# A change to a kernel

A Trainium2 kernel in Tile. Each change is traced through the code before it is run; then its result is given, and at the end why.

## The inputs

From the reference program:

~~~python
kernel_name = 'mk_flamingo_gated_d2_seqx_r4_4d8f2a'
~~~

The reference program's inputs, by name, type and shape:

~~~text
x: float32 [8, 256, 256]
ctx_1024: float32 [8, 256, 256]
g_xattn: float32 [2]
g_ffn: float32 [2]
L0_xattn_Wq: float32 [256, 256]
L0_xattn_bq: float32 [256]
L0_xattn_Wk: float32 [256, 256]
L0_xattn_bk: float32 [256]
L0_xattn_Wv: float32 [256, 256]
L0_xattn_bv: float32 [256]
L0_xattn_Wo: float32 [256, 256]
L0_xattn_bo: float32 [256]
L0_ffn_slot_init: float32 [64, 256]
L0_ffn_slot_scale: float32 [64, 1]
L0_ffn_w1: float32 [128, 512]
L0_ffn_b1: float32 [128]
L0_ffn_w2: float32 [64, 128]
L0_ffn_b2: float32 [64]
L0_ffn_gru_wih: float32 [768, 256]
L0_ffn_gru_whh: float32 [768, 256]
L0_ffn_gru_bih: float32 [768]
L0_ffn_gru_bhh: float32 [768]
L0_ffn_wv: float32 [256, 256]
L0_ffn_bv: float32 [256]
L0_ffn_wo: float32 [256, 256]
L0_ffn_bo: float32 [256]
L0_ffn_tau: float32 [1]
L1_xattn_gamma_media: float32 [256]
L1_xattn_beta_media: float32 [256]
L1_xattn_gamma_lat: float32 [256]
L1_xattn_beta_lat: float32 [256]
L1_xattn_Wq: float32 [256, 1024]
L1_xattn_bq: float32 [1024]
L1_xattn_Wkv: float32 [256, 2048]
L1_xattn_bkv: float32 [2048]
L1_xattn_Wo: float32 [1024, 256]
L1_xattn_bo: float32 [256]
L1_ffn_clip_x: float32 [1]
L1_ffn_clip_down: float32 [1]
L1_ffn_w_gate: float32 [704, 256]
L1_ffn_w_up: float32 [704, 256]
L1_ffn_w_down: float32 [256, 704]
~~~

## The kernel

This version passes the check below. Parts that the changes do not touch are left out, as marked.

~~~python
from collections import deque
from contextlib import ExitStack
import concourse.bass as bass
import concourse.tile as tile
from concourse import mybir
from concourse.masks import make_identity
from concourse._compat import with_exitstack
F32 = mybir.dt.float32
F32R = mybir.dt.float32r
BF16 = mybir.dt.bfloat16
I8 = mybir.dt.int8
AF = mybir.ActivationFunctionType
ALU = mybir.AluOpType
AX = mybir.AxisListType
PSUM = bass.MemoryType.PSUM
DRAM = bass.MemoryType.DRAM
P = 128
B, S, D = 8, 256, 256
EPS = 1e-5
H0, DK0 = 16, 16
HG = 4
NG = H0 // HG
NROW = 4 * DK0
NSLOT = 64
H1, DH1 = 8, 128
INNER = H1 * DH1
NKEY = 2 * S
NI = 704
IC = 6
IL = NI - (IC - 1) * P
NB = 4
QMAX = 127.0
WARM = (14, 8, 15, 9)
SLOT_SETS = ((0,), (1,), (2, 3), (4, 5), (6, 7))
class Queue:
    def __init__(self):
        self.work = deque()
        self.credit = 0.0
    def add(self, pieces):
        self.work.extend(pieces)
    def spend(self, amount):
        self.credit += amount
        while self.work and self.credit > 0:
            cost, go = self.work.popleft()
            self.credit -= cost
            go()
    def until(self, mark):
        while any(go is mark for _, go in self.work):
            cost, go = self.work.popleft()
            self.credit -= cost
            go()
    def share(self, n, due):
        total, most = 0.0, 0.0
        for cost, go in self.work:
            total += cost
            if go in due:
                most = max(most, (total - self.credit) / max(1, due[go] - n))
        return most or total
    def drain(self):
        while self.work:
            self.work.popleft()[1]()
def merge(a, b, lead, every):
    out, b = [], deque(b)
    for n, piece in enumerate(a):
        out.append(piece)
        if n >= lead and (n - lead) % every == 0 and b:
            out.append(b.popleft())
    return out + list(b)
@with_exitstack
def flamingo_kernel(ctx: ExitStack, tc: tile.TileContext, a: dict, out: bass.AP):
    nc = tc.nc
    V, A, G, T = nc.vector, nc.scalar, nc.gpsimd, nc.tensor
    keep = ctx.enter_context(tc.tile_pool(name="keep", bufs=1))
    small = ctx.enter_context(tc.tile_pool(name="small", bufs=3))
    dram = ctx.enter_context(tc.tile_pool(name="dram", bufs=2, space=DRAM))
    banks = ExitStack()
    psum = banks.enter_context(tc.tile_pool(name="psum", bufs=4, space=PSUM))
    BANKS = {"m": 4, "z": 3, "s": 1}
    def bank(tag, dtype=F32):
        return psum.tile([P, 512], dtype, tag=tag, name=f"bank_{tag}", bufs=BANKS[tag])
    x_in = a["x"].rearrange("b (t p) d -> b p t d", p=P)
    c_in = a["ctx_1024"].rearrange("b (t p) d -> b p t d", p=P)
    xs, cs = [], []
    for b in range(B):
        xs.append(keep.tile([P, 2, D], F32, tag=f"x{b}", name=f"x{b}"))
        cs.append(keep.tile([P, 2, D], F32, tag=f"c{b}", name=f"c{b}"))
    def load_tokens(b, queue):
        queue.dma_start(out=xs[b], in_=x_in[b])
        queue.dma_start(out=cs[b], in_=c_in[b])
    def rows(pool, tag, ap, n, queue):
        t = pool.tile([P, n], F32, tag=tag, name=tag)
        queue.dma_start(out=t, in_=ap.partition_broadcast(P))
        return t
    def column(pool, tag, ap, n):
        t = pool.tile([P, n], F32, tag=tag, name=tag)
        nc.sync.dma_start(out=t, in_=ap.rearrange("(c p) -> p c", p=P))
        return t
    def weight(pool, tag, ap, n, bufs=1):
        t = pool.tile([P, ap.shape[0] // P, n], F32, tag=tag, name=tag, bufs=bufs)
        nc.sync.dma_start(out=t, in_=ap.rearrange("(c p) n -> p c n", p=P))
        return t
    left1 = ExitStack()
    w1 = left1.enter_context(tc.tile_pool(name="w1", bufs=1))
    w1kv = w1.tile([P, 2, 2 * INNER], F32, tag="w1kv", name="w1kv")
    w1q = w1.tile([P, 2, INNER], F32, tag="w1q", name="w1q")
    prep_cm = tc.tile_pool(name="prep", bufs=1)
    pp_ = prep_cm.__enter__()
    right0 = ExitStack()
    w0 = right0.enter_context(tc.tile_pool(name="w0", bufs=1, side="right"))
    at0 = right0.enter_context(tc.tile_pool(name="at0", bufs=2, side="right"))
    own = {"xn": xs[5], "xnT": cs[5], "q": xs[6], "k": cs[6], "oT": xs[7], "o": cs[7]}
    wk_n, wq_n = xs[4], cs[4]
    wk, wq = (w0.tile([P, 2, D], F32, tag=n, name=n) for n in ("wk", "wq"))
    bk_n, bq_n = (pp_.tile([P, 2], F32, tag=n, name=n) for n in ("bkn", "bqn"))
    bk, bq = (w0.tile([P, 2], F32, tag=n, name=n) for n in ("bk", "bq"))
# ... lines 116 to 125 left out
    def load_by_place():
        for m in range(2):
            for t, name in ((bk, "L0_xattn_bk"), (bq, "L0_xattn_bq")):
                bias = a[name].rearrange("(h e) -> e h", e=DK0)
                nc.sync.dma_start(out=t[:, m : m + 1], in_=bias[m * 8 : (m + 1) * 8, :])
    def by_place():
        for t, n in ((wk, wk_n), (wq, wq_n)):
            A.copy(t.rearrange("p c (e h) -> p c e h", e=DK0), n.rearrange("p c (h e) -> p c e h", e=DK0))
        G.tensor_scalar(bq4, bq, DK0**-0.5, None, ALU.mult)
    ident = keep.tile([P, P], F32, tag="ident", name="ident")
    make_identity(nc, ident)
    pick = w0.tile([2 * HG, HG], F32, tag="pick", name="pick")
    V.tensor_tensor(pick, ident[: 2 * HG, :HG], ident[: 2 * HG, HG : 2 * HG], ALU.add)
    def operand_pairs(pool, n):
        pairs = []
        for i in range(n):
            q = pool.tile([NROW + 2 * HG, HG, S], F32R, tag=f"qs{i}", name=f"qs{i}")
            k = pool.tile([NROW + 2 * HG, HG, S], F32R, tag=f"ks{i}", name=f"ks{i}")
            V.tensor_copy(k[NROW:, :, :], pick[:, :, None].to_broadcast([2 * HG, HG, S]))
            pairs.append((q, k))
        return pairs
    pairs_a, pairs_b = operand_pairs(pp_, 2), operand_pairs(w0, 2)
    zero = pp_.tile([P, 1], F32, tag="zero", name="zero")
# ... lines 149 to 151 left out
    for which, width, first, second in (("q", 160, 2, 3), ("k", 144, 1, 3)):
        t = pp_.tile([P, 4, width], F32R, tag=f"spread{which}", name=f"spread{which}")
        G.tensor_copy(t, zero[:, :, None].to_broadcast([P, 4, width]))
        for at in (first, second):
# ... lines 156 to 159 left out
    ident_b = keep.tile([P, P], BF16, tag="identb", name="ident_b")
    V.tensor_copy(ident_b, ident)
    ones = keep.tile([P, P], F32, tag="ones", name="ones")
    G.memset(ones, 1.0)
    mhalf = keep.tile([P, 2], F32, tag="mhalf", name="mhalf")
    G.memset(mhalf, -0.5)
    scal = keep.tile([P, 7], F32, tag="scal", name="scal")
    clip = keep.tile([P, 2], F32, tag="clip", name="clip")
    gate = keep.tile([P, 4], F32, tag="gate", name="gate")
    tau = keep.tile([P, 1], F32, tag="tau", name="tau")
    itau = keep.tile([P, 1], F32, tag="itau", name="itau")
    g_x0, g_x1, g_f0, g_f1 = gate[:, 0:1], gate[:, 1:2], gate[:, 2:3], gate[:, 3:4]
    amax = keep.tile([P, B], F32, tag="amax", name="amax")
    powers = []
    def ln_stats(src, name):
        st = small.tile([P, 2, 6], F32, tag=f"st{name}", name="st")
        mv = small.tile([P, 2, 2], F32, tag=f"mv{name}", name="mv")
        for i in range(2):
            V.bn_stats(st[:, i, :], src[:, i, :])
            V.bn_aggr(mv[:, i, :], st[:, i, :])
        rstd = small.tile([P, 2], F32, tag=f"rs{name}", name="rstd")
        V.tensor_scalar(rstd, mv[:, :, 1], EPS, None, ALU.add)
        powers.append(G.tensor_tensor(rstd, rstd, mhalf, ALU.pow).ins)
        return mv, rstd
    def ln_apply(dst, src, mv, scale):
        for i in range(2):
            V.tensor_scalar(
                dst[:, i, 0:D], src[:, i, :], mv[:, i, 0:1], scale[:, i : i + 1], ALU.subtract, ALU.mult
            )
    def transpose_pair(src, tag):
        pt = bank(tag).rearrange("p (c t) -> p c t", c=2)
        for c in range(2):
            for t in range(2):
                T.transpose(pt[:, c, t * P : (t + 1) * P], src[:, t, c * P : (c + 1) * P], ident)
        return pt
    def add_bias(b, row):
        return [G.tensor_tensor(xs[b][:, t, :], xs[b][:, t, :], row, ALU.add) for t in range(2)][-1]
    gbo_a, gbo_f, gbo_b = (keep.tile([P, D], F32, tag=n, name=n) for n in ("gboa", "gbof", "gbob"))
    def load_scalars():
        for at, n, name in (
            (0, 2, "g_xattn"),
            (2, 2, "g_ffn"),
            (4, 1, "L0_ffn_tau"),
            (5, 1, "L1_ffn_clip_x"),
            (6, 1, "L1_ffn_clip_down"),
        ):
            nc.sync.dma_start(out=scal[:, at : at + n], in_=a[name].partition_broadcast(P))
        for row, name in ((gbo_a, "L0_xattn_bo"), (gbo_f, "L0_ffn_bo"), (gbo_b, "L1_xattn_bo")):
            nc.sync.dma_start(out=row, in_=a[name].partition_broadcast(P))
    def gates():
        A.activation(gate, scal[:, 0:4], AF.Tanh)
        A.activation(clip, scal[:, 5:7], AF.Sigmoid)
        A.activation(tau, scal[:, 4:5], AF.Abs)
        V.tensor_scalar(tau, tau, 0.1, None, ALU.add)
        V.reciprocal(itau, tau)
        for row, g in ((gbo_a, g_x0), (gbo_f, g_f0), (gbo_b, g_x1)):
            G.tensor_scalar(row, row, g, None, ALU.mult)
    w1T = w0.tile([P, 4, P], F32, tag="w1T", name="w1T")
    w2T = w0.tile([P, NSLOT], F32, tag="w2T", name="w2T")
    wihT = w0.tile([P, 2, 3 * D], F32, tag="wihT", name="wihT")
    wvT = w0.tile([P, 2, D], F32, tag="wvT", name="wvT")
    woT = w0.tile([P, 2, D], F32, tag="woT", name="woT")
    slots = w0.tile([P, D], F32, tag="slots", name="slots")
    b1c = w0.tile([P, 1], F32, tag="b1c", name="b1c")
    b2s = w0.tile([P, NSLOT], F32, tag="b2s", name="b2s")
    bvc = w0.tile([P, 2], F32, tag="bvc", name="bvc")
    gh = w0.tile([P, 3 * D], F32, tag="gh", name="gh")
    bihn = w0.tile([P, D], F32, tag="bihn", name="bihn")
    whhT = pp_.tile([P, 2, 3 * D], F32, tag="whhT", name="whhT", bufs=1)
    slotsT = pp_.tile([P, 2, P], F32, tag="slotsT", name="slotsT", bufs=1)
# ... lines 230 to 233 left out
        for at in (first, first + 2 * D)
    )
    stage += [xs[3], cs[3]]
    def turn_weight(dst, src, rn):
        loads, turns = [], []
        for r in range(0, rn, 2):
            st = {}
            def load(r=r, st=st):
                st["n"] = stage.popleft()
                nc.sync.dma_start(
                    out=st["n"], in_=src[r * P : (r + 2) * P, :].rearrange("(r p) d -> p r d", p=P)
                )
            def turn(r=r, st=st):
                A.copy(dst[:, :, r * P : (r + 2) * P], transpose_pair(st["n"], "s"))
# ... lines 248 to 250 left out
    def prepare_slots():
        st = {}
        def load_slots():
            st["s"] = pp_.tile([P, 1], F32, tag="sscale", name="sscale")
# ... lines 255 to 260 left out
            st["w2"] = pp_.tile([NSLOT, P], F32, tag="w2n", name="w2n")
# ... lines 262 to 265 left out
        def turn_slots():
            V.tensor_scalar(slots, slots, st["s"], None, ALU.mult)
            V.tensor_scalar(b2s, b2s, itau, None, ALU.mult)
            pt = bank("s")
            for c in range(2):
                T.transpose(pt[:, c * P : (c + 1) * P], slots[:, c * P : (c + 1) * P], ident)
            T.transpose(pt[:, 2 * P : 2 * P + NSLOT], st["w2"], ident[:NSLOT, :NSLOT])
            A.copy(slotsT, pt[:, : 2 * P].rearrange("p (c s) -> p c s", c=2))
            A.copy(w2T, pt[:, 2 * P : 2 * P + NSLOT])
        def turn_w1():
            pt = bank("s")
            for c in range(4):
                T.transpose(pt[:, c * P : (c + 1) * P], st["w1"][:, c * P : (c + 1) * P], ident)
            A.copy(w1T, pt.rearrange("p (c h) -> p c h", c=4))
            st["m"] = pp_.tile([P, 2], F32, tag="smean", name="smean")
            V.tensor_reduce(st["m"], slotsT[:, :, :NSLOT], AX.X, ALU.add)
            V.tensor_scalar(st["m"], st["m"], 1.0 / NSLOT, None, ALU.mult)
        def bias1():
            pb = bank("s")
            for c in range(2):
                T.matmul(pb[:, 0:1], w1T[:, 2 + c, :], st["m"][:, c : c + 1], start=c == 0, stop=c == 1)
            V.tensor_tensor(b1c, pb[:, 0:1], st["b1"], ALU.add)
# ... lines 288 to 290 left out
        def load():
            st["ih"] = stage.popleft().rearrange("p c d -> p (c d)")
            nc.sync.dma_start(out=st["ih"], in_=a["L0_ffn_gru_bih"][: 2 * D].partition_broadcast(P))
            nc.sync.dma_start(out=bihn, in_=a["L0_ffn_gru_bih"][2 * D :].partition_broadcast(P))
            nc.sync.dma_start(out=gh, in_=a["L0_ffn_gru_bhh"].partition_broadcast(P))
        def go():
            G.tensor_tensor(gh[:, : 2 * D], gh[:, : 2 * D], st["ih"], ALU.add)
            for at, n in ((0, 512), (512, 256)):
                pg = bank("s")
                for c in range(2):
                    T.matmul(
                        pg[:, :n], slotsT[:, c, :], whhT[:, c, at : at + n], start=c == 0, stop=c == 1
                    )
                V.tensor_tensor(gh[:, at : at + n], pg[:, :n], gh[:, at : at + n], ALU.add)
# ... lines 305 to 333 left out
    bq4 = w0.tile([P, 2], F32, tag="bq4", name="bq4")
    bq4_n = pp_.tile([P, 2], F32, tag="bq4n", name="bq4n")
    G.tensor_scalar(bq4_n, bq_n, DK0**-0.5, None, ALU.mult)
    def values_tile(pool):
        v = pool.tile([P, 2, H0, 2 * DK0], F32, tag="ve", name="ve")
        G.memset(v[:, :, :, DK0:], 1.0)
        return v
    places = {"a": (pp_, pairs_a, values_tile(pp_)), "b": (at0, pairs_b, values_tile(w0))}
    xn1 = w0.tile([P, 4, D + 1], F32, tag="xn1", name="xn1")
    G.memset(xn1[:, :, D : D + 1], 1.0)
    class Batch0:
        def __init__(self, b):
            self.b = b
            self.s = "a" if b == 0 else "b"
            self.pool, self.pairs, self.ve = places[self.s]
            self.e, self.nm, self.o = {}, {}, None
        def bank(self):
            return bank("m" if self.b == 0 else "z")
        def tmp(self, dtype=F32, name="t"):
            if self.b == 0:
                return own[name]
            return self.pool.tile([P, 2, S], dtype, tag="t", name=name, bufs=4)
        def halves(self, name):
            if self.b > 1:
                return self.tmp(F32R, "hi"), self.tmp(F32R, "lo")
            return (
                pp_.tile([P, 2, S], F32R, tag=f"{i}{name}{self.b}", name=f"{i}{name}") for i in ("hi", "lo")
            )
        def turned(self, src):
            return transpose_pair(src, "m" if self.b == 0 else "z")
        def split(self, name, full):
            hi, lo = self.halves(name)
            V.tensor_copy(hi, full)
            eng = V if self.b < 2 else G
            eng.tensor_tensor(lo, full, hi.bitcast(F32), ALU.subtract)
            if self.b < 2:
                return hi, lo
            name += self.s
            d = dram.tile([2, D, S], F32, tag=f"d{name}", name=f"d{name}")
            for i, x in enumerate((hi, lo)):
                nc.sync.dma_start(out=d[i].rearrange("(m p) t -> p m t", p=P), in_=x.bitcast(F32))
            return d.rearrange("i (e h) t -> i e h t", e=DK0)
        def norm(self):
            b = self.b
            self.xn = self.tmp(name="xn")
            mv, rstd = ln_stats(xs[b], "a" + self.s)
            ln_apply(self.xn, xs[b], mv, rstd)
            if b > 1:
                add_bias(b, gbo_a)
        def turn_c(self):
            self.cT = self.pool.tile([P, 2, S], F32, tag="cT", name="cT", bufs=1)
            A.copy(self.cT, self.turned(cs[self.b]))
        def turn_x(self):
            self.xnT = self.tmp(name="xnT")
            self.turned_x = V.tensor_copy(self.xnT, self.turned(self.xn)).ins
        def project(self, w, src):
            pp = self.bank().rearrange("p (m t) -> p m t", m=2)
            for m in range(2):
                for c in range(2):
                    T.matmul(
                        pp[:, m, :],
                        w[:, c, m * P : (m + 1) * P],
                        src[:, c, :],
                        start=c == 0,
                        stop=c == 1,
                    )
            return pp
        def query(self):
            w, bias = (wq_n, bq4_n) if self.b < 2 else (wq, bq4)
            pp = self.project(w, self.xnT)
            q = self.tmp(name="q")
            for m in range(2):
                A.activation(q[:, m, :], pp[:, m, :], AF.Identity, bias=bias[:, m : m + 1], scale=DK0**-0.5)
            self.dq = self.split("q", q)
        def key(self):
            w, bias = (wk_n, bk_n) if self.b < 2 else (wk, bk)
            pp = self.project(w, self.cT)
            k = self.tmp(name="k")
            for m in range(2):
                A.activation(k[:, m, :], pp[:, m, :], AF.Identity, bias=bias[:, m : m + 1])
            self.dk = self.split("k", k)
# ... lines 415 to 466 left out
        def scores(self, g, qc):
            q, k = self.pairs[g % 2]
            if qc == 0:
                self.nm[g] = small.tile([P, 2, 2 * HG], F32R, tag=f"nm0{self.s}", name="nm0")
            full = small.tile([P, HG], F32, tag=f"nf0{self.s}", name="nf0")
# ... lines 472 to 481 left out
            V.tensor_tensor(self.nm[g][:, qc, HG:], full, hi.bitcast(F32), ALU.subtract)
        def maxima(self, g):
            q = self.pairs[g % 2][0]
            pt = self.bank()
            for qc in range(2):
                T.transpose(pt[: 2 * HG, qc * P : (qc + 1) * P], self.nm[g][:, qc, :].bitcast(F32), ident)
            A.copy(q[NROW:, :, :], pt[: 2 * HG, None, :S].to_broadcast([2 * HG, HG, S]))
        def exps(self, g, half):
            q, k = self.pairs[g % 2]
            e = self.pool.tile([P, 2, 2, S], F32, tag="e", name="e", bufs=2)
            for i in range(2):
                j = 2 * half + i
                ps = self.bank().rearrange("p (c t) -> p c t", c=2)
                for kc in range(2):
                    T.matmul(
                        ps[:, kc, :], k[:, j, kc * P : (kc + 1) * P], q[:, j, :], start=True, stop=True
                    )
                A.activation(e[:, i, :, :], ps, AF.Exp)
            self.e[half] = e
        def sums(self, g):
# ... lines 502 to 513 left out
            self.oS = self.pool.tile([P, S], F32, tag="oS", name="oS", bufs=1)
            A.copy(self.oS, po)
        def divide(self, g):
            if g == 0:
                self.o = self.tmp(name="o") if self.b == 0 else at0.tile([P, 2, D], F32, tag="o", name="o", bufs=1)
# ... lines 519 to 522 left out
            rs = small.tile([P, 2, HG], F32, tag=f"rs0{self.s}", name="rs0")
# ... lines 524 to 531 left out
        def turn_o(self):
            self.oT = self.tmp(name="oT")
            A.copy(self.oT, self.turned(self.o))
# ... lines 535 to 547 left out
    def layer0():
        bs = [Batch0(b) for b in range(B)]
        out = [[] for _ in range(B)]
        def piece(cost, obj, name, *args):
            return (cost, lambda: getattr(obj, name)(*args))
        def head(me, groups):
            return [
                piece(0.0, me, "norm"),
                piece(0.5, me, "turn_c"),
                piece(1.8, me, "key"),
                piece(0.5, me, "turn_x"),
                piece(1.8, me, "query"),
            ] + [piece(0.0, me, "stack", g) for g in groups]
        def maxima(me, g):
            return [piece(0.5, me, "scores", g, qc) for qc in range(2)] + [piece(0.1, me, "maxima", g)]
        for b in range(2):
# ... lines 564 to 597 left out
    class Slots:
        def __init__(self, batches):
            self.batches = batches
            self.n = len(batches)
            self.r = self.n * NSLOT
            self.done = lambda: None
        def norm(self, i):
            b = self.batches[i]
            half = xn1[:, 2 * i : 2 * i + 2, :]
            ln_apply(half, xs[b], *ln_stats(xs[b], "b"))
            add_bias(b, gbo_f)
        def wide(self, name):
            return at0.tile([P, 2 * S], F32, tag="wide", name=name, bufs=2)
# ... lines 611 to 623 left out
        def choose(self):
            n = 2 * self.n
            pl = bank("s")[:, : n * NSLOT].rearrange("p (t s) -> p t s", t=n)
            for t in range(n):
                T.matmul(pl[:, t, :], self.hT[:, t * P : (t + 1) * P], w2T, start=True, stop=True)
            self.lg = at0.tile([P, 4, NSLOT], F32, tag="lg", name="lg", bufs=1)[:, :n, :]
            V.scalar_tensor_tensor(
                self.lg, pl, itau, b2s[:, None, :].to_broadcast([P, n, NSLOT]), ALU.mult, ALU.add
            )
        def best(self):
            n, lg = 2 * self.n, self.lg
            top = small.tile([P, 4, 8], F32, tag="top", name="top", bufs=1)
# ... lines 636 to 644 left out
            sm = small.tile([P, 4], F32, tag="sm", name="sm")
            V.tensor_reduce(sm[:, :n], ex, AX.X, ALU.add)
            V.reciprocal(sm[:, :n], sm[:, :n])
            self.al = at0.tile([P, 2, 2, NSLOT], F32, tag="al", name="al", bufs=1)[:, :, : self.n, :]
# ... lines 649 to 656 left out
        def gather(self):
# ... lines 658 to 661 left out
            self.alT = at0.tile([P, 2, P], F32, tag="alT", name="alT", bufs=1)
# ... lines 663 to 673 left out
            ws = small.tile([P, 1], F32, tag="ws", name="ws")
            V.tensor_scalar(ws[:r], pi[:r, D : D + 1], 1e-8, None, ALU.add)
            V.reciprocal(ws[:r], ws[:r])
            self.gi = at0.tile([P, D], F32, tag="s", name="gi", bufs=2)
            V.tensor_scalar(self.gi[:r], pi[:r, :D], ws[:r], None, ALU.mult)
        def turn2(self, src):
            r = self.r
            pt = bank("s")
            for c in range(2):
                T.transpose(pt[:, c * P : c * P + r], src[:r, c * P : (c + 1) * P], ident[:r, :r])
            dst = at0.tile([P, 2, P], F32, tag="turn2", name="turn2", bufs=2)
            V.tensor_copy(dst[:, :, :r], pt[:, : 2 * P].rearrange("p (c t) -> p c t", c=2)[:, :, :r])
            return dst
        def gru(self):
            r = self.r
            giT = self.turn2(self.gi)
            def gates(at, n):
                pg = bank("s")
                for c in range(2):
                    T.matmul(
                        pg[:r, :n], giT[:, c, :r], wihT[:, c, at : at + n], start=c == 0, stop=c == 1
                    )
                return pg
# ... lines 697 to 701 left out
            n = at0.tile([P, D], F32, tag="s", name="n", bufs=2)
# ... lines 703 to 706 left out
            hn = at0.tile([P, D], F32, tag="s", name="hn", bufs=2)
# ... lines 708 to 711 left out
        def values(self):
# ... lines 713 to 715 left out
            self.svT = at0.tile([P, 2, P], F32, tag="turn2", name="svT", bufs=2)
# ... lines 717 to 727 left out
        def outputs(self):
            r = self.r
            po = bank("s")
            for c in range(2):
                T.matmul(po[:r, :D], self.svT[:, c, :r], woT[:, c, :], start=c == 0, stop=c == 1)
            self.svo = at0.tile([P, D], F32, tag="s", name="svo", bufs=2)
            V.tensor_copy(self.svo[:r], po[:r, :D])
        def scatter(self, i):
            at = slice(i * NSLOT, (i + 1) * NSLOT)
            po = bank("s").rearrange("p (t d) -> p t d", t=2)
            for t in range(2):
                T.matmul(po[:, t, :], self.alT[at, t, :], self.svo[at, :], start=True, stop=True)
            x = xs[self.batches[i]]
            V.scalar_tensor_tensor(x, po, g_f0, x, ALU.mult, ALU.add)
# ... lines 742 to 764 left out
    for b in range(2, B):
        side.add(merge(work0[b], waiting, 1, 2))
        waiting = []
        for s in slot_sets:
            if s.batches[-1] == b:
                waiting = s.pieces()
    side.add(waiting)
    load_scalars()
    for go in fill_loads:
# ... lines 774 to 778 left out
    HEAD, LAG = 5, 10
# ... lines 780 to 800 left out
    at1 = left1.enter_context(tc.tile_pool(name="at1", bufs=2, reuse_waits="tile"))
    w1o = at1.tile([P, H1, D], F32, tag="w1o", name="w1o", bufs=1)
    gm, bm, gl, bl, bq1, bk1, bv1 = (cols1[t] for t in ("gm", "bm", "gl", "bl", "bq", "bk", "bv"))
    nc.sync.dma_start(out=w1o, in_=a["L1_xattn_Wo"].rearrange("(c p) n -> p c n", p=P))
    class Batch1:
        def __init__(self, b):
            self.b = b
            self.q, self.k, self.v, self.e = {}, {}, {}, {}
            self.km = {}
        def media(self):
            self.kvT = at1.tile([P, 2, NKEY], F32, tag="kvT", name="kvT")
            self.mT = self.kvT[:, :, :S]
            if self.b == 0:
                self.cn, self.mT = own["k"], cs[0]
            else:
                self.cn = at1.tile([P, 2, D], F32, tag="tn", name="cn")
            ln_apply(self.cn, cs[self.b], *ln_stats(cs[self.b], "c"))
        def latents(self):
            b = self.b
            self.ln = at1.tile([P, 2, D], F32, tag="tn", name="ln")
            ln_apply(self.ln, xs[b], *ln_stats(xs[b], "d"))
            add_bias(b, gbo_b)
            ln_apply(self.ln, self.ln, *ln_stats(self.ln, "f"))
        def turn(self, which):
            if which == "m":
                src, g, be, dst = self.cn, gm, bm, self.mT
            else:
                src, g, be, dst = self.ln, gl, bl, self.kvT[:, :, S:]
            pt = transpose_pair(src, "m")
            V.tensor_scalar(dst[:, 0, :], pt[:, 0, :], g[:, 0:1], be[:, 0:1], ALU.mult, ALU.add)
            A.activation(dst[:, 1, :], pt[:, 1, :], AF.Identity, bias=be[:, 1:2], scale=g[:, 1:2])
        def query(self, hp):
            pq = bank("m").rearrange("p (h t) -> p h t", h=2)
            q = at1.tile([P, 2, S], F32, tag="q1", name="q1")
# ... lines 835 to 865 left out
        def key(self, h):
            pk = bank("m")
            self.k[h] = at1.tile([P, NKEY], F32, tag="k1", name="k1")
# ... lines 869 to 878 left out
        def value(self, hp, half, early=False):
            if hp not in self.v:
                v = at1.tile([P, 4, 2 * P], F32, tag="v1", name="v1")
# ... lines 882 to 896 left out
        def softmax(self, h):
            e = self.e[h] = at1.tile([P, 2, NKEY], F32, tag="e1", name="e1")
            nm = small.tile([P, 2], F32, tag="nm1", name="nm1")
            sums = small.tile([P, 2], F32, tag="sum1", name="sum1")
            rs = small.tile([P, 2], F32, tag="rs1", name="rs1")
# ... lines 902 to 914 left out
        def turn_e(self, h):
            self.eT = at1.tile([P, 4, S], F32, tag="eT1", name="eT1")
# ... lines 917 to 928 left out
        def sums(self, h):
            if h == 0:
                self.oT = at1.tile([P, H1, S], F32, tag="oT1", name="oT1", bufs=1)
# ... lines 932 to 941 left out
        def project(self, qc):
# ... lines 943 to 952 left out
            if self.b == B - 1:
                at = slice(qc, qc + 1)
            elif qc == 1:
                at = slice(0, 2)
            else:
                return
            x = xs[self.b][:, at, :]
            V.scalar_tensor_tensor(x, self.pp[:, at, :], g_x1, x, ALU.mult, ALU.add)
        def norm(self):
            b = self.b
            self.xl = at1.tile([P, 2, D], F32, tag="tn", name="xl")
            mv, rstd = ln_stats(xs[b], "e")
            if b == B - 1:
                ends = small.tile([P, 2, 2], F32, tag="ends", name="ends")
                for i, op in enumerate((ALU.max, ALU.min)):
                    for t in range(2):
                        V.tensor_reduce(ends[:, t, i : i + 1], xs[b][:, t, :], AX.X, op)
                for t in range(2):
                    V.tensor_scalar(
                        ends[:, t, :], ends[:, t, :], mv[:, t, 0:1], rstd[:, t : t + 1], ALU.subtract, ALU.mult
                    )
                V.tensor_reduce(amax[:, b : b + 1], ends, AX.XY, ALU.max, apply_absolute_value=True)
            ln_apply(self.xl, xs[b], mv, rstd)
            if b < B - 1:
                V.tensor_reduce(amax[:, b : b + 1], self.xl, AX.XY, ALU.max, apply_absolute_value=True)
        def turn_x(self):
            A.copy(cs[self.b], transpose_pair(self.xl, "m"))
    def ffn_weights():
        right0.close()
        fw = ctx.enter_context(tc.tile_pool(name="fw", bufs=1, side="right", reuse_waits="tile"))
        fs = left2.enter_context(tc.tile_pool(name="fs", bufs=2, side="right", reuse_waits="tile"))
        wg_s = fw.tile([P, IC], F32, tag="wgs", name="wg_s")
        wu_s = fw.tile([P, IC], F32, tag="wus", name="wu_s")
        wgT = fw.tile([P, 2, IC * P], BF16, tag="wgT", name="wgT")
        wuT = fw.tile([P, 2, IC * P], BF16, tag="wuT", name="wuT")
        wdT = fw.tile([P, IC, D], BF16, tag="wdT", name="wdT")
        wd_row = fw.tile([P, D], F32, tag="wdrow", name="wd_row")
        def quantize(dst, src, recip, q):
            V.tensor_scalar(q, src, recip, None, ALU.mult)
            A.copy(dst, q)
        def weight_scale(scale, src):
            n = src.shape[1]
            rec = fs.tile([P, n], F32, tag=f"wrec{n}", name="wrec")
            V.tensor_reduce(scale, src, AX.X, ALU.max, apply_absolute_value=True)
            V.tensor_scalar(scale, scale, 1.0 / QMAX, None, ALU.mult)
            V.reciprocal(rec, scale)
            return rec
        def quantize_up(dst, scale, src):
            st = {}
            def load():
                st["n"] = fs.tile([P, IC, D], F32, tag="wup", name="wup")
                G.memset(st["n"][IL:, IC - 1, :], 1.0)
                nc.sync.dma_start(
                    out=st["n"][:, : IC - 1, :],
                    in_=src[: (IC - 1) * P, :].rearrange("(r p) d -> p r d", p=P),
                )
                nc.sync.dma_start(out=st["n"][:IL, IC - 1, :], in_=src[(IC - 1) * P :, :])
            def scales():
                st["r"] = weight_scale(scale, st["n"])
            def turn(r):
                def go():
                    q = fs.tile([P, 2, D], BF16, tag="wqb", name="wqb")
                    for i in range(2):
                        t = fs.tile([P, NI], I8, tag="wtmp", name="wtmp")
                        quantize(q[:, i, :], st["n"][:, r + i, :], st["r"][:, r + i : r + i + 1], t[:, :D])
                    pt = bank("z", BF16).rearrange("p (c t) -> p c t", c=2)
                    for c in range(2):
                        for i in range(2):
                            T.transpose(pt[:, c, i * P : (i + 1) * P], q[:, i, c * P : (c + 1) * P], ident_b)
                    V.tensor_copy(dst[:, :, r * P : (r + 2) * P], pt)
                return go
            return load, [scales] + [turn(r) for r in range(0, IC, 2)]
        def quantize_down():
            st = {}
            def load():
                st["n"] = fs.tile([P, 2, NI], F32, tag="wdn", name="wdn", bufs=1)
                nc.sync.dma_start(
                    out=st["n"], in_=a["L1_ffn_w_down"].rearrange("(r p) i -> p r i", p=P)
                )
            def scales():
                st["s"] = fs.tile([P, 2], F32, tag="wds", name="wds")
                st["r"] = weight_scale(st["s"], st["n"])
                pr = bank("z")
                for r in range(2):
                    dg = fs.tile([P, P], F32, tag="diag", name="diag")
                    V.tensor_scalar(dg, ident, st["s"][:, r : r + 1], None, ALU.mult)
                    T.matmul(pr[:, r * P : (r + 1) * P], ones, dg, start=True, stop=True)
                V.tensor_copy(wd_row, pr[:, :D])
            def turn(r):
                def go():
                    q = fs.tile([P, NI], BF16, tag="wqd", name="wqd")
                    t = fs.tile([P, NI], I8, tag="wtmp", name="wtmp")
# ... lines 1045 to 1069 left out
        ffn.update(wg_s=wg_s, wu_s=wu_s, wgT=wgT, wuT=wuT, wdT=wdT, wd_row=wd_row)
        side.add([(0.7, go) for go in work])
    ffn = {}
    left2 = ExitStack()
    def keep_busy(to, n):
        w = ffn["wdT"].rearrange("p i d -> p (i d)")[:, :512]
        for _ in range(n):
            T.matmul(to, w[:, :P], w, start=True, stop=True)
    def attention1():
        bs = [Batch1(b) for b in range(B)]
        steps = [(b, h) for b in range(B) for h in range(H1)]
        due = {ready[b]: 6 * b - 2 for b in range(1, B)}
        def ahead(n, k):
            n += k
            return steps[n] if n < len(steps) else None
# ... lines 1085 to 1097 left out
        last = None
# ... lines 1099 to 1142 left out
        me = bs[B - 1]
        me.turn_e(H1 - 1)
        side.drain()
        me.sums(H1 - 1)
        with tc.issue_after(me.out):
            A.activation(small.tile([P, 2], F32, tag="junk", name="junk"), clip, AF.Silu)
        me.project(0)
        me.project(1)
        with tc.issue_after(me.projected):
            keep_busy(bank("s"), WARM[0])
        me.norm()
        me.turn_x()
    attention1()
# ... lines 1156 to 1158 left out
    p_big = ctx.enter_context(tc.tile_pool(name="p_big", bufs=3, space=PSUM, reuse_waits="tile"))
    p_one = ctx.enter_context(tc.tile_pool(name="p_one", bufs=2, space=PSUM, reuse_waits="tile"))
    def big():
        return p_big.tile([P, 1024], F32, tag="big", name="big")
    def one():
        return p_one.tile([P, 512], F32, tag="one", name="one")
    wg_s, wu_s, wgT, wuT, wdT, wd_row = (ffn[n] for n in ("wg_s", "wu_s", "wgT", "wuT", "wdT", "wd_row"))
    with (
        tc.tile_pool(name="ffn", bufs=1, reuse_waits="tile") as fk,
        tc.tile_pool(name="ffn2", bufs=2, reuse_waits="tile") as fp,
    ):
        hs = []
        for n in range(NB):
            h = fk.tile([P, IC, 512], F32, tag=f"h{n}", name=f"h{n}")
            G.memset(h[IL:, IC - 1, :], 0.0)
            hs.append(h)
        hmax = fk.tile([P, 3 * NB], F32, tag="hmax", name="hmax")
        G.memset(hmax, 0.0)
        def act_scale(maxima, clip_col, name, after):
            m = fk.tile([P, 2], F32, tag=f"m{name}", name=f"m{name}")
            V.tensor_reduce(m[:, 0:1], maxima, AX.X, ALU.max)
            pt = one()
            T.transpose(pt[:1, :P], m[:, 0:1], ident)
            V.tensor_reduce(m[:1, 1:2], pt[:1, :P], AX.X, ALU.max)
            pb = one()
            bc = T.matmul(pb[:, 0:1], ones[:1, :], m[:1, 1:2], start=True, stop=True)
            with tc.issue_after(bc.ins):
                keep_busy(one(), after)
            s = fk.tile([P, 1], F32, tag=f"s{name}", name=f"s{name}")
            V.tensor_scalar(s, pb[:, 0:1], clip_col, 1.0 / QMAX, ALU.mult, ALU.mult)
            r = fk.tile([P, 1], F32, tag=f"r{name}", name=f"r{name}")
            V.reciprocal(r, s)
            return s, r
        def quantize(engines, dst, src, r, name):
            q = fp.tile(list(src.shape), I8, tag=f"q{name}", name=f"q{name}", bufs=3)
            to_int, to_bf16 = engines
            if to_int == "A":
                A.mul(q, src, r)
            else:
                V.tensor_scalar(q, src, r, None, ALU.mult)
            (A.copy if to_bf16 == "A" else V.tensor_copy)(dst, q)
        sx, rx = act_scale(amax, clip[:, 0:1], "x", WARM[1])
        cg = fk.tile([P, IC], F32, tag="cg", name="cg")
        cu = fk.tile([P, IC], F32, tag="cu", name="cu")
        V.tensor_scalar(cg, wg_s, sx, None, ALU.mult)
        V.tensor_scalar(cu, wu_s, sx, None, ALU.mult)
        xqT = fk.tile([P, 2, B * S], BF16, tag="xqT", name="xqT")
        def quantize_tokens(b):
            at = slice(b * S, (b + 1) * S)
            quantize(("VV", "AA", "AV")[min(b, 2) if b < 3 else 1], xqT[:, :, at], cs[b], rx, "x")
        def expand(n):
            cols = slice(n * 512, (n + 1) * 512)
            for i in range(IC):
                m = min(P, NI - i * P)
                pg = big().rearrange("p (w t) -> p w t", w=2)
                for w, wT in enumerate((wgT, wuT)):
                    for c in range(2):
                        ins = T.matmul(
                            pg[:m, w, :],
                            wT[:, c, i * P : i * P + m],
                            xqT[:, c, cols],
                            start=c == 0,
                            stop=c == 1,
                        ).ins
                sg = fp.tile([P, 512], F32, tag="sg", name="sg", bufs=3)
                A.activation(sg[:m, :], pg[:m, 0, :], AF.Silu, scale=cg[:m, i : i + 1])
                h = hs[n][:m, i, :]
                if i % 3 == 0:
                    up = fp.tile([P, 512], F32, tag="up", name="up")
                    A.activation(up[:m, :], pg[:m, 1, :], AF.Identity, scale=cu[:m, i : i + 1])
                    G.tensor_tensor(h, up[:m, :], sg[:m, :], ALU.mult)
                else:
                    V.scalar_tensor_tensor(
                        h, pg[:m, 1, :], cu[:m, i : i + 1], sg[:m, :], ALU.mult, ALU.mult
                    )
                last = n == NB - 1
                if hold and i in (2, 5):
                    largest()
                if i == 2:
                    hold.append((3 * n, n, 0, 3))
                elif i == 4 and last:
                    hold.append((3 * n + 1, n, 3, 5))
                elif i == 5:
                    hold.append((3 * n + 2, n, 5 if last else 3, 6))
            return ins
        hold = []
        def largest():
            at, n, lo, hi = hold.pop(0)
            V.tensor_reduce(
                hmax[:, at : at + 1], hs[n][:, lo:hi, :], AX.XY, ALU.max, apply_absolute_value=True
            )
        for n in range(NB):
            for b in (2 * n, 2 * n + 1):
                quantize_tokens(b)
            if n:
                expand(n - 1)
        filled = expand(NB - 1)
        while hold:
            largest()
        with tc.issue_after(filled):
            keep_busy(one(), WARM[2])
        sh, rh = act_scale(hmax, clip[:, 1:2], "h", WARM[3])
        V.tensor_scalar(sh, sh, g_f1, None, ALU.mult)
        srow = fk.tile([P, D], F32, tag="srow", name="srow")
        V.tensor_scalar(srow, wd_row, sh, None, ALU.mult)
        out_v = out.rearrange("b (t p) d -> b p t d", p=P)
        for b, kind in enumerate(("VV", "AV", "AV", "VA", "AV", "AV", "VA", "AV")):
            h = hs[b // 2][:, :, (b % 2) * S : (b % 2 + 1) * S]
            hq = fp.tile([P, IC, S], BF16, tag="hq", name="hq", bufs=3)
            half = IC // 2
            if b in (0, B - 1):
                quantize("VV", hq[:, :half, :], h[:, :half, :], rh, "h0")
                quantize("AV" if b else "AA", hq[:, half:, :], h[:, half:, :], rh, "h1")
            else:
                quantize(kind, hq, h, rh, "h")
            pd = one().rearrange("p (t d) -> p t d", t=2)
            for t in range(2):
                for i in range(IC):
                    m = min(P, NI - i * P)
                    T.matmul(
                        pd[:, t, :],
                        hq[:m, i, t * P : (t + 1) * P],
                        wdT[:m, i, :],
                        start=i == 0,
                        stop=i == IC - 1,
                    )
            y = fp.tile([P, 2, D], F32, tag="y", name="y", bufs=3)
            V.tensor_tensor(y, pd, srow[:, None, :].to_broadcast([P, 2, D]), ALU.mult)
            add = V if b == B - 1 else G
            add.tensor_tensor(y, y, xs[b], ALU.add)
            nc.sync.dma_start(out=out_v[b], in_=y)
_INS = [
# ... lines 1291 to 1300 left out
_OUTS = [((B, S, D), "float32")]
def kernel(**inputs):
# ... lines 1303 to 1309 left out
    for name in _INS:
        a = _np.ascontiguousarray(inputs[name])
        arrays[f"in_{name}_dram"] = a
        args[name] = nc.dram_tensor(
# ... lines 1314 to 1316 left out
    for i, (shape, dtype) in enumerate(_OUTS):
        dt = _mybir.dt.from_np(_np.dtype(dtype))
        outs.append(nc.dram_tensor(f"out_{i}_dram", shape, dt, kind="ExternalOutput").ap())
# ... lines 1320 to 1325 left out
~~~

## The check

Each version is built for the chip and then run in the instruction-level simulator with its race detector on. The run must end, and the outputs must be finite and agree with the reference within bounds. A version can fail by a data race, a semaphore race, a deadlock, NaN or inf, wrong values, a read of memory that it has not written, or a refusal by the build. The simulator fills memory that was never written with NaN and refuses most reads of bytes that still belong to an earlier tile. Tile gives a tile its slot at its first write; tiles of one tag take their slots in the order in which the code first writes them, while other ready work may be reordered; a deadlock over slots is found when the kernel is built.

## Change 1, to the kernel above

~~~diff
--- before.py
+++ after.py
@@ -169,7 +169,7 @@
     tau = keep.tile([P, 1], F32, tag="tau", name="tau")
     itau = keep.tile([P, 1], F32, tag="itau", name="itau")
     g_x0, g_x1, g_f0, g_f1 = gate[:, 0:1], gate[:, 1:2], gate[:, 2:3], gate[:, 3:4]
-    amax = keep.tile([P, B], F32, tag="amax", name="amax")
+    amax = keep.tile([P, B + 3], F32, tag="amax", name="amax")
     powers = []
     def ln_stats(src, name):
         st = small.tile([P, 2, 6], F32, tag=f"st{name}", name="st")
@@ -187,7 +187,9 @@
                 dst[:, i, 0:D], src[:, i, :], mv[:, i, 0:1], scale[:, i : i + 1], ALU.subtract, ALU.mult
             )
     def transpose_pair(src, tag):
-        pt = bank(tag).rearrange("p (c t) -> p c t", c=2)
+        return turned_in(bank(tag), src)
+    def turned_in(place, src):
+        pt = place.rearrange("p (c t) -> p c t", c=2)
         for c in range(2):
             for t in range(2):
                 T.transpose(pt[:, c, t * P : (t + 1) * P], src[:, t, c * P : (c + 1) * P], ident)
@@ -963,7 +965,7 @@
             self.xl = at1.tile([P, 2, D], F32, tag="tn", name="xl")
             mv, rstd = ln_stats(xs[b], "e")
             if b == B - 1:
-                ends = small.tile([P, 2, 2], F32, tag="ends", name="ends")
+                ends = amax[:, b:].rearrange("p (t i) -> p t i", t=2)
                 for i, op in enumerate((ALU.max, ALU.min)):
                     for t in range(2):
                         V.tensor_reduce(ends[:, t, i : i + 1], xs[b][:, t, :], AX.X, op)
@@ -971,12 +973,12 @@
                     V.tensor_scalar(
                         ends[:, t, :], ends[:, t, :], mv[:, t, 0:1], rstd[:, t : t + 1], ALU.subtract, ALU.mult
                     )
-                V.tensor_reduce(amax[:, b : b + 1], ends, AX.XY, ALU.max, apply_absolute_value=True)
+                self.late = lambda: ln_apply(self.xl, xs[b], mv, rstd)
+                return
             ln_apply(self.xl, xs[b], mv, rstd)
-            if b < B - 1:
-                V.tensor_reduce(amax[:, b : b + 1], self.xl, AX.XY, ALU.max, apply_absolute_value=True)
+            V.tensor_reduce(amax[:, b : b + 1], self.xl, AX.XY, ALU.max, apply_absolute_value=True)
         def turn_x(self):
-            A.copy(cs[self.b], transpose_pair(self.xl, "m"))
+            A.copy(cs[self.b], turned_in(bank("m"), self.xl))
     def ffn_weights():
         right0.close()
         fw = ctx.enter_context(tc.tile_pool(name="fw", bufs=1, side="right", reuse_waits="tile"))
@@ -986,6 +988,7 @@
         wgT = fw.tile([P, 2, IC * P], BF16, tag="wgT", name="wgT")
         wuT = fw.tile([P, 2, IC * P], BF16, tag="wuT", name="wuT")
         wdT = fw.tile([P, IC, D], BF16, tag="wdT", name="wdT")
+        G.memset(wdT[IL:, IC - 1, :], 0.0)
         wd_row = fw.tile([P, D], F32, tag="wdrow", name="wd_row")
         def quantize(dst, src, recip, q):
             V.tensor_scalar(q, src, recip, None, ALU.mult)
@@ -1151,8 +1154,8 @@
         with tc.issue_after(me.projected):
             keep_busy(bank("s"), WARM[0])
         me.norm()
-        me.turn_x()
-    attention1()
+        return me
+    final = attention1()
     left2.close()
     left1.close()
     banks.close()
@@ -1172,32 +1175,35 @@
             h = fk.tile([P, IC, 512], F32, tag=f"h{n}", name=f"h{n}")
             G.memset(h[IL:, IC - 1, :], 0.0)
             hs.append(h)
-        hmax = fk.tile([P, 3 * NB], F32, tag="hmax", name="hmax")
-        G.memset(hmax, 0.0)
-        def act_scale(maxima, clip_col, name, after):
+        hmax = fk.tile([P, 2 * NB + 1], F32, tag="hmax", name="hmax")
+        def act_scale(maxima, clip_col, name, after, between=None):
             m = fk.tile([P, 2], F32, tag=f"m{name}", name=f"m{name}")
-            V.tensor_reduce(m[:, 0:1], maxima, AX.X, ALU.max)
+            V.tensor_reduce(m[:, 0:1], maxima, AX.X, ALU.max, apply_absolute_value=True)
+            if between:
+                between()
             pt = one()
-            T.transpose(pt[:1, :P], m[:, 0:1], ident)
-            V.tensor_reduce(m[:1, 1:2], pt[:1, :P], AX.X, ALU.max)
-            pb = one()
-            bc = T.matmul(pb[:, 0:1], ones[:1, :], m[:1, 1:2], start=True, stop=True)
-            with tc.issue_after(bc.ins):
+            rows = T.matmul(pt[:, :P], m[:, 0:1].to_broadcast([P, P]), ident, start=True, stop=True)
+            with tc.issue_after(rows.ins):
                 keep_busy(one(), after)
+            V.tensor_reduce(m[:, 1:2], pt[:, :P], AX.X, ALU.max)
             s = fk.tile([P, 1], F32, tag=f"s{name}", name=f"s{name}")
-            V.tensor_scalar(s, pb[:, 0:1], clip_col, 1.0 / QMAX, ALU.mult, ALU.mult)
+            V.tensor_scalar(s, m[:, 1:2], clip_col, 1.0 / QMAX, ALU.mult, ALU.mult)
             r = fk.tile([P, 1], F32, tag=f"r{name}", name=f"r{name}")
             V.reciprocal(r, s)
             return s, r
         def quantize(engines, dst, src, r, name):
-            q = fp.tile(list(src.shape), I8, tag=f"q{name}", name=f"q{name}", bufs=3)
             to_int, to_bf16 = engines
+            q = fp.tile(list(src.shape), I8, tag=f"q{name}{to_bf16}", name=f"q{name}", bufs=7 if to_bf16 == "D" else 1)
             if to_int == "A":
                 A.mul(q, src, r)
             else:
                 V.tensor_scalar(q, src, r, None, ALU.mult)
-            (A.copy if to_bf16 == "A" else V.tensor_copy)(dst, q)
-        sx, rx = act_scale(amax, clip[:, 0:1], "x", WARM[1])
+            if to_bf16 == "D":
+                G.dma_start(out=dst, in_=q)
+            else:
+                return (A.copy if to_bf16 == "A" else V.tensor_copy)(dst, q).ins
+        sx, rx = act_scale(amax, clip[:, 0:1], "x", WARM[1], final.late)
+        A.copy(cs[B - 1], turned_in(one(), final.xl))
         cg = fk.tile([P, IC], F32, tag="cg", name="cg")
         cu = fk.tile([P, IC], F32, tag="cu", name="cu")
         V.tensor_scalar(cg, wg_s, sx, None, ALU.mult)
@@ -1205,7 +1211,7 @@
         xqT = fk.tile([P, 2, B * S], BF16, tag="xqT", name="xqT")
         def quantize_tokens(b):
             at = slice(b * S, (b + 1) * S)
-            quantize(("VV", "AA", "AV")[min(b, 2) if b < 3 else 1], xqT[:, :, at], cs[b], rx, "x")
+            quantize(("VV", "AV", "AD", "VD", "AD", "AD", "AD", "AD")[b], xqT[:, :, at], cs[b], rx, "x")
         def expand(n):
             cols = slice(n * 512, (n + 1) * 512)
             for i in range(IC):
@@ -1214,17 +1220,17 @@
                 for w, wT in enumerate((wgT, wuT)):
                     for c in range(2):
                         ins = T.matmul(
-                            pg[:m, w, :],
-                            wT[:, c, i * P : i * P + m],
+                            pg[:, w, :],
+                            wT[:, c, i * P : (i + 1) * P],
                             xqT[:, c, cols],
                             start=c == 0,
                             stop=c == 1,
                         ).ins
-                sg = fp.tile([P, 512], F32, tag="sg", name="sg", bufs=3)
+                sg = fp.tile([P, 512], F32, tag="sg", name="sg", bufs=4)
                 A.activation(sg[:m, :], pg[:m, 0, :], AF.Silu, scale=cg[:m, i : i + 1])
                 h = hs[n][:m, i, :]
-                if i % 3 == 0:
-                    up = fp.tile([P, 512], F32, tag="up", name="up")
+                if (n, i) in by_pool:
+                    up = fp.tile([P, 512], F32, tag="up", name="up", bufs=3)
                     A.activation(up[:m, :], pg[:m, 1, :], AF.Identity, scale=cu[:m, i : i + 1])
                     G.tensor_tensor(h, up[:m, :], sg[:m, :], ALU.mult)
                 else:
@@ -1235,13 +1241,14 @@
                 if hold and i in (2, 5):
                     largest()
                 if i == 2:
-                    hold.append((3 * n, n, 0, 3))
+                    hold.append((2 * n, n, 0, 3))
                 elif i == 4 and last:
-                    hold.append((3 * n + 1, n, 3, 5))
+                    hold.append((2 * n + 1, n, 3, 5))
                 elif i == 5:
-                    hold.append((3 * n + 2, n, 5 if last else 3, 6))
+                    hold.append((2 * n + 1 + last, n, 5 if last else 3, 6))
             return ins
         hold = []
+        by_pool = {(0, 1)} | {(n, i) for n in range(NB) for i in (0, 3, 4)} - {(0, 0), (NB - 1, 4)}
         def largest():
             at, n, lo, hi = hold.pop(0)
             V.tensor_reduce(
@@ -1262,31 +1269,34 @@
         srow = fk.tile([P, D], F32, tag="srow", name="srow")
         V.tensor_scalar(srow, wd_row, sh, None, ALU.mult)
         out_v = out.rearrange("b (t p) d -> b p t d", p=P)
-        for b, kind in enumerate(("VV", "AV", "AV", "VA", "AV", "AV", "VA", "AV")):
+        for b, kind in enumerate(("VV", "VV", "AD", "VD", "AD", "AD", "AD", "AD")):
             h = hs[b // 2][:, :, (b % 2) * S : (b % 2 + 1) * S]
-            hq = fp.tile([P, IC, S], BF16, tag="hq", name="hq", bufs=3)
+            hq = fp.tile([P, IC, S], BF16, tag="hq", name="hq", bufs=8)
             half = IC // 2
-            if b in (0, B - 1):
+            if b == 0:
                 quantize("VV", hq[:, :half, :], h[:, :half, :], rh, "h0")
-                quantize("AV" if b else "AA", hq[:, half:, :], h[:, half:, :], rh, "h1")
+                halves = quantize("AA", hq[:, half:, :], h[:, half:, :], rh, "h1")
             else:
-                quantize(kind, hq, h, rh, "h")
+                with tc.issue_after(halves):
+                    quantize(kind, hq, h, rh, "h")
             pd = one().rearrange("p (t d) -> p t d", t=2)
             for t in range(2):
                 for i in range(IC):
-                    m = min(P, NI - i * P)
                     T.matmul(
                         pd[:, t, :],
-                        hq[:m, i, t * P : (t + 1) * P],
-                        wdT[:m, i, :],
+                        hq[:, i, t * P : (t + 1) * P],
+                        wdT[:, i, :],
                         start=i == 0,
                         stop=i == IC - 1,
                     )
             y = fp.tile([P, 2, D], F32, tag="y", name="y", bufs=3)
-            V.tensor_tensor(y, pd, srow[:, None, :].to_broadcast([P, 2, D]), ALU.mult)
-            add = V if b == B - 1 else G
-            add.tensor_tensor(y, y, xs[b], ALU.add)
-            nc.sync.dma_start(out=out_v[b], in_=y)
+            for at in (slice(0, 2),) if b < B - 1 else (slice(0, 1), slice(1, 2)):
+                n = at.stop - at.start
+                V.tensor_tensor(
+                    y[:, at, :], pd[:, at, :], srow[:, None, :].to_broadcast([P, n, D]), ALU.mult
+                )
+                V.tensor_tensor(y[:, at, :], y[:, at, :], xs[b][:, at, :], ALU.add)
+                nc.sync.dma_start(out=out_v[b][:, at, :], in_=y[:, at, :])
 _INS = [
     "x", "ctx_1024", "g_xattn", "g_ffn",
     "L0_xattn_Wq", "L0_xattn_bq", "L0_xattn_Wk", "L0_xattn_bk",
~~~

### Trace

1. The diff in order.
 - `amax` grows from 8 to 11 columns.
 - `transpose_pair` is split into `turned_in(place, src)`.
 - `norm` for the last batch puts `ends` in `amax[:, 7:]` and defers `ln_apply` to `self.late`.
 - `turn_x` uses `turned_in(bank("m"), ...)`.
 - `wdT[IL:, 5, :]` gets a memset.
 - `attention1` returns `me` and no longer calls `me.turn_x()` for the last batch.
 - `hmax` has 9 columns and loses its memset.
 - `act_scale` uses a broadcast matmul, an absolute maximum and a `between` hook.
 - `quantize` gets per-path tags and a GpSimd DMA path.
 - `final.xl` is turned into `one()`.
 - The `expand` matmuls are full width; `sg`, `up`, `by_pool` and the `hold` indices change.
 - The down projection uses full partitions, `hq` has 8 buffers, and an `issue_after(halves)` is added.
 - The last output is written in two halves.

2. `amax`: with b = 7, `amax[:, 7:]` is columns 7..10, and the rearrange with t=2 gives [P,2,2]. The four `tensor_reduce` writes fill all four, and two `tensor_scalar` ops normalise them in place. Batches 0..6 fill columns 0..6. The minima may be negative, and `apply_absolute_value=True` in `act_scale` covers that. All 11 columns are written before the read.

3. Is the broadcast matmul the right value? `m[:, 0:1].to_broadcast([P, P])` as lhsT gives out[i, j] = sum over k of m[k]·ident[k, j] = m[j]. Every partition receives the row of maxima, so the reduction over `pt[:, :P]` gives the global maximum on all 128 partitions. The output is 128 fp32 columns in one bank, both inputs are in SBUF, and start=True sets the group. `m[:, 1:2]` is written after `m[:, 0:1]` is read and is a different column. This closes.

4. PSUM: `p_big` takes 3×2 banks and `p_one` takes 2, which is 8. The first writes of tag "one" run in order: `pt`, the `keep_busy` tile, then the `turned_in` tile. The third needs one of the two slots, and that of `pt` is freed by the V reduction, which depends on neither later tile. Taken alone, no cycle arises.

5. `hmax` without its memset, run by hand.
 - n=0: i=2 appends column 0; i=5 pops it and appends column 1.
 - n=1: i=2 pops column 1 and appends column 2; i=5 pops it and appends column 3.
 - n=3: i=2 appends column 6, i=4 appends 2·3+1 = 7, and i=5 pops 6 and appends 2·3+1+1 = 8. The `while hold` loop then writes 7 and 8.
 Columns 0..8 are all written. The ranges 0:3, 3:5 and 5:6 cover `IC` = 6.

6. Full-width operands: IL = 704 − 640 = 64. `wgT` has 768 columns; `turn(r)` with r = 0, 2, 4 fills 256 each, and rows 64.. of the last chunk are set to 1.0 in `st["n"]`. `pg[64:]` at i=5 is therefore finite, and `sg`, `h` and `up` read only `[:m]`. In the down projection `wdT[64:, 5, :]` is zero and `h[64:, 5, :]` is zero by `G.memset(h[IL:, ...])`, so `hq` is zero there. The memset starts at partition 64. The writes of `wdT` in `quantize_down` are partly left out; the old `[:m]` reads do not contradict rows 0..63.

7. `quantize` with "D": `G.dma_start(out=dst, in_=q)` casts int8 to bf16. The Trainium skill's DMA page ties a cast to SWDGE, and the issuer is GpSimd. The shapes match: [P,2,256] for tokens and [P,6,256] for `hq`. Tile orders the matmul readers on the DMA. `qxD` has 7 slots for 6 tiles, and so has `qhD`. The single-slot tags `qxV` and `qhV` see V write and V read, then reuse. `halves` is set at b=0 by an `AA` call, which returns `.ins`. No None is used.

8. Space in the `ffn2` pool: hq 24576, qhD 10752, qhV 1536, h0 and h1 1536, qx 4096, sg 8192, up 6144, y 6144, which is 62976 bytes. `ffn` holds about 49152 + 8192 + 1024 plus small tiles, about 59 KB. `keep` is about 38 KB and `fw` about 10.5 KB, with a few KB for `small`. The sum is near 175 KB, against about 208 KB usable.

9. The last output: for b=7 the slices are 0:1 and 1:2 with n=1, and the broadcast shape is [P,1,256]. Each tensor_tensor has at most one PSUM input. The DMA halves write disjoint rows. `by_pool` parses as the union of {(0,1)} with a set difference and is defined before the first call of `expand`.

10. `self.late`: who owns the bytes of `xl`? In `norm` the line `self.xl = at1.tile([P, 2, D], F32, tag="tn", name="xl")` is unchanged, and for b=7 the function now returns before any write to it. A tile gets its slot at its first write, so `xl` has no slot when `attention1` returns. Next come `left2.close()`, `left1.close()` and `banks.close()`. `left1` holds `at1`, so the pool ends with `xl` never written.

11. Is `xl` moved to a lasting pool anywhere? `final.late` calls `ln_apply(self.xl, xs[b], mv, rstd)`, with `mv` and `rstd` from `small`, which is still open, and `xs` from `keep`. Only `xl` is from `at1`. No printed line rebinds it. Its first write comes inside `act_scale`, after `ffn` and `ffn2` are open and after `G.memset(h[IL:, IC - 1, :], 0.0)` has claimed slots for `hs`.

12. Do those bytes overlap? `w1` holds 16384 + 8192 bytes at least, and `at1` lies beside it on the left stack with about 60 KB (w1o 8 KB, kvT 8 KB, tn 4 KB, and so on). `ffn` and `ffn2` take about 120 KB from the same freed region, and `hs` alone takes 48 KB. A slot of tag "tn" lies inside the new pools' range.

13. What follows: `xl` asks for a slot of a pool whose space has been handed on. The new pools' tiles wait for the old pool's tiles to be freed, and `xl` can be freed only after the transposes in `turned_in(one(), final.xl)`. Those stand third in tag "one", behind `pt`, which needs `m` from the new pool. If `m` or an earlier tile waits on the old pool, the chain closes: `m` on `at1`, `at1` on the `xl` readers, these on `pt`, `pt` on `m`. `reuse_waits="tile"` could narrow the wait to overlapping tiles. Then `hs` and `xl` contend for the same bytes, and only an order that puts `xl` wholly first would be clean. The printed code does not show how the builder treats a first write after the close.

14. Weighing: steps 2 to 9 close. The fault is the deferred first write of `xl` in a closed pool. The likeliest first sign is a slot that can never be granted, found as a deadlock at the build. A refusal of the late use, or a read of bytes owned by another tile, are the alternatives. A pass would need tile-level waits to place `xl` before its successors. The forecast is a failure by deadlock, with moderate certainty.

Verdict before the run: it deadlocks (chance of passing: 30 in 100).

### Result

The version deadlocked.

~~~text
DeadlockException: Deadlock detected!
  line 1330, in kernel: with _tile.TileContext(nc) as tc:
~~~

## Trying a fix

Step 10 found it. The message names only a deadlock as `with _tile.TileContext(nc) as tc` at line 1330 exits; it names no tile. `final.late` needs storage that outlives `at1`; `cs[B - 1]` in `keep` does, costs no bytes and is the copy's destination already.

~~~diff
--- before.py
+++ after.py
@@ -963,5 +963,5 @@
         def norm(self):
             b = self.b
-            self.xl = at1.tile([P, 2, D], F32, tag="tn", name="xl")
+            self.xl = cs[b] if b == B - 1 else at1.tile([P, 2, D], F32, tag="tn", name="xl")
             mv, rstd = ln_stats(xs[b], "e")
             if b == B - 1:
~~~

No tile of `at1` is now first written after `left1.close()`. Batch 7's context was last needed by `media`, the transposes read `cs[7]` before the copy overwrites it through PSUM, and the shapes agree because D equals S. No space is added. What remains is a second fault hidden by the build failure, such as slot order in the PSUM tag "one", the casting DMAs or the full-width operands; the counts for these close, so a pass is likelier. Chance of passing: 80 in 100.

The patched version passed the check.

The passed run confirms that the late write into `at1` was the fault, and the patch cures it; the patched version was not run on a chip. No run shows which tiles formed the cycle. The deferred `ln_apply` stays, so no part of the change is given up. Writing `xl` over `cs[B - 1]` adds a wait for that batch's last reads of the context, which `media` made long before. No other printed place needs it, though parts of `Batch1` and of `attention1` are left out, so that `media` is the last reader of the context rests on the printed lines and the passed run.

## Why change 1 failed

Tile gives a tile its slot at its first write, and a deadlock over slots is found when the kernel is built; both come from the stated behaviour of the check. Of tiles placed by offset that overlap, Tile keeps the first writes in program order, and each waits for the last use of the tiles written earlier on its bytes. After `left1.close()` the bytes of `at1` can go to the pools opened next, whose tiles can wait for the tiles of `at1` to be freed, and no order exists where freeing `xl` needs one of those new tiles. `m` is a likely candidate: `pt` needs it, and the transposes that read `xl` stand behind `pt` in tag "one". Before the change `norm` wrote `xl` and `me.turn_x()` read it inside `attention1()`, ahead of `left1.close()`, and that order protected the unchanged allocation from `at1`.

On a chip. The build stops while the instructions are being ordered, so no program exists and nothing reaches a chip.

The trace in hindsight. Steps 10 and 11 decided it and hold: the first write of `xl` falls after `left1.close()`, and no printed line rebinds the tile.

Step 7 is false in one sentence: "The single-slot tags `qxV` and `qhV` see V write and V read, then reuse". Token batch 1 has kind "AV", so `A.mul` writes its `qxV` tile, and `qhV` serves only b=1 and is not reused.

Step 12's overlap of a "tn" slot with the new pools is an inference about placement, which neither the message nor the run of the patched version confirms. The patched version keeps the broadcast matmul, the `hmax` layout and the DMA casts, so its pass settles those doubts for the check.

To carry over. When a change defers a tile's first write, compare the place of that write with the close of the tile's pool, and ask whether that write or the tile's later uses need tiles of the pools opened afterwards.
